# A change to a kernel

A Trainium2 kernel in raw Bass for eight cores. Each change is traced through the code before it is run; then its result is given, and at the end why.

## The inputs

From the reference program:

~~~python
kernel_name = 'mk_adj_preln_d2_adj_r2_28f679'
~~~

The reference program's inputs, by name, type and shape, before any split over the cores:

~~~text
x: float32 [3327, 512]
adj: float32 [3327, 3327]
L0_gnn_weight: float32 [512, 512]
L0_gnn_bias: float32 [512]
L1_gnn_rel_pair_index: int32 [10000, 2]
L1_gnn_Wq: float32 [512, 512]
L1_gnn_bq: float32 [512]
L1_gnn_Wk: float32 [512, 512]
L1_gnn_bk: float32 [512]
~~~

## The kernel

This version passes the check below. Parts that the changes do not touch are left out, as marked.

~~~python
from contextlib import ExitStack
import concourse.bass as bass
import concourse.mybir as mybir
import numpy as np
ALU = mybir.AluOpType
ACT = mybir.ActivationFunctionType
AX = mybir.AxisListType
F32 = mybir.dt.float32
F16 = mybir.dt.float16
BF16 = mybir.dt.bfloat16
I32 = mybir.dt.int32
U32 = mybir.dt.uint32
CORES = 8
P = 128
BANK = 512
N, D = 3327, 512
C = D // P
T = -(-N // P)
NP = T * P
R = -(-N // CORES)
BLOCKS = [(b, min(P, R - b)) for b in range(0, R, P)]
FIRST_ROWS = [min(c * R, N - R) for c in range(CORES)]
HEADS = 8
DK = D // HEADS
PAIRS = 10000
EPS = 1e-5
PARTS = 4
PART_ROWS = P // PARTS
PART_COLS = D // PARTS
assert BLOCKS[-1][1] == PART_ROWS
MASKED = 1e30
SELF_SCORE = 1e-7
GROUP = P
GROUPS = NP // GROUP
H_SCALE = 8.0
ADJ_SCALE = 256.0
G_SCALE = 0.5
W_SCALE = 64.0
def spans(sizes):
    firsts = [sum(sizes[:k]) for k in range(len(sizes))]
    return list(zip(firsts, sizes)), [k for k, n in enumerate(sizes) for _ in range(n)]
LOADS, LOAD_OF = spans([1] * 8 + [2] * 9)
STEPS, STEP_OF = spans([1] * 8 + [2] * 9)
LEAD = 3
COUNTS = {9: (0, 2), 10: (2, 2), 11: (4, 2), 13: (6, 2), 14: (8, 2)}
LATE_COUNTS = [(10, 9), (19, 7)]
CHUNKS = [*COUNTS.values(), *LATE_COUNTS]
RING = 8
H_RING = 4
WARM_UP = 16
W_LOAD = 11
W_STEP = 11
W_OPS = 2
assert (len(STEPS) - W_STEP) * W_OPS == 3 * C
assert all(sum(n for _, n in parts) == T for parts in (LOADS, STEPS, CHUNKS))
def gnn_kernel(nc, dram):
    with ExitStack() as ctx:
        own = {
            "x1": ctx.enter_context(nc.sbuf_tensor("x1_own", [P, len(BLOCKS), D], F32)),
            "h2": ctx.enter_context(nc.sbuf_tensor("h2_own", [P, len(BLOCKS), D], F32)),
            "x1_last": ctx.enter_context(nc.sbuf_tensor("x1_last", [P, PART_COLS], F32)),
            "h2_last": ctx.enter_context(nc.sbuf_tensor("h2_last", [P, PART_COLS], F32)),
            "rstd": ctx.enter_context(nc.sbuf_tensor("rstd_own", [P, len(BLOCKS)], F32)),
            "flag": ctx.enter_context(nc.sbuf_tensor("flag", [1, 1], I32)),
        }
        psum = ctx.enter_context(nc.psum_tensor("psum", [P, 8, BANK], F32))
        own["h2_acc"] = [psum[:, bank, :] for bank in (2, 3, C)]
        stored = [ctx.enter_context(nc.semaphore(f"stored{b}")) for b in range(len(BLOCKS))]
        flag_made = ctx.enter_context(nc.semaphore("flag_made"))
        unpacked = ctx.enter_context(nc.semaphore("unpacked"))
        h2_kept = ctx.enter_context(nc.semaphore("h2_kept"))
        engines = (nc.sync, nc.gpsimd, nc.scalar, nc.vector, nc.tensor)
        finish_rows = own_rows(nc, dram, own, psum, stored, flag_made, ctx)
        for engine in engines:
            engine.br("rows_end")
        with nc.body("general_path"):
            for engine in engines:
                for b in range(len(BLOCKS)):
                    engine.wait_ge(stored[b], 16)
            last = len(BLOCKS) - 1
            for b in range(last):
                nc.vector.tensor_scalar(own["h2"][:, b, :], own["h2_acc"][b], own["rstd"][:, b:b + 1], None, ALU.mult)
            ins = nc.vector.tensor_scalar(own["h2_last"][:], own["h2_last"][:], own["rstd"][:, last:], None, ALU.mult)
            ins.then_inc(h2_kept, 1)
            for engine in engines:
                engine.wait_ge(h2_kept, 1)
            for name in ("x1", "h2"):
                for q in range(PARTS):
                    nc.sync.dma_start(own[name][0:PART_ROWS, len(BLOCKS) - 1, q * PART_COLS:(q + 1) * PART_COLS],
                                      own[name + "_last"][q * PART_ROWS:(q + 1) * PART_ROWS, :]).then_inc(unpacked, 16)
            for engine in engines:
                engine.wait_ge(unpacked, 16 * 2 * PARTS)
            with ExitStack() as full:
                h2_all = full.enter_context(nc.sbuf_tensor("h2_all", [P, T, D], F32))
                kT = full.enter_context(nc.sbuf_tensor("kT", [P, C, NP], F32))
# ... lines 96 to 100 left out
        for engine in engines:
            engine.wait_ge(flag_made, 1)
        ones_found = nc.values_load(own["flag"][0:1, 0:1], min_val=0, max_val=2 * P * T * R,
                                     skip_runtime_bounds_check_because="it is a sum over elements of adj")
        for engine in engines:
            engine.br_cond(ones_found > 0, "general_path", "rows_done")
        nc.switch_bb("rows_done")
        for b in range(len(BLOCKS)):
            nc.sync.wait_ge(stored[b], 16)
def own_rows(nc, dram, own, psum, stored, flag_made, ctx):
    with ExitStack() as buffers:
        def sb(name, shape, dt):
            return buffers.enter_context(nc.sbuf_tensor(name, shape, dt))
        def sem(name):
            return ctx.enter_context(nc.semaphore(name))
        x1, h2, flag = own["x1"], own["h2"], own["flag"]
# ... lines 117 to 122 left out
        g_hi = sb("g_hi", [P, C, R], F16)
        g_lo = sb("g_lo", [P, C, R], F16)
        w_raw = sb("w_raw", [P, C, D], F32)
        w_hi = sb("w_hi", [P, C, D], F16)
        w_lo = sb("w_lo", [P, C, D], F16)
        bias = sb("bias", [P, D], F32)
        rows_out = sb("rows_out", [P, len(BLOCKS) - 1, D], F32)
        x1_last, h2_last = own["x1_last"], own["h2_last"]
        bias_last = sb("bias_last", [P, PART_COLS], F32)
        rows_last = sb("rows_last", [P, PART_COLS], F32)
        spread_last = sb("spread_last", [P, 6], F32)
        own_part = sb("own_part", [P, PARTS, 6], F32)
        spread_parts = sb("spread_parts", [P, PARTS + 1, 6], F32)
        same_row = sb("same_row", [P, P], F32)
        SETS = T + len(BLOCKS)
        bn6 = sb("bn6", [P, SETS, 2, 6], F32)
        mv = sb("mv", [P, SETS, 2], F32)
        turn = sb("turn", [P, T, 2], F32)
        rstd = sb("rstd", [P, T], F32)
        line = sb("line", [P, T, 2], F32)
        minus_mean = sb("minus_mean", [P, len(BLOCKS)], F32)
        rstd_own = own["rstd"]
        minus_half = sb("minus_half", [P, max(n for _, n in STEPS)], F32)
# ... lines 146 to 152 left out
        h32 = [psum[:, C + k, :] for k in range(H_RING)]
        flag_acc = psum[0:1, 0, 0:1]
        h2_acc = own["h2_acc"]
        LAST = len(BLOCKS) - 1
        ROW_ORDER = [0, 1, LAST, 2]
        PLACE = {b: k for k, b in enumerate(ROW_ORDER)}
        HALF_COLS = [slice(0, D // 2), slice(D // 2, D)]
        HALF_ROWS = [slice(0, R // 2), slice(R // 2, R)]
        last_product = psum[:, C + LAST, 0:PART_COLS]
        spread_acc = psum[:, 1, 0:(PARTS + 1) * 6]
        def part(q):
            return slice(q * PART_ROWS, (q + 1) * PART_ROWS), slice(q * PART_COLS, (q + 1) * PART_COLS)
        def product(b):
            return psum[:, C + b, :]
        x_in = [sem(f"x_in{g}") for g in range(len(LOADS))]
        adj_in = [sem(f"adj_in{g}") for g in range(len(LOADS))]
        w_in = sem("w_in")
        bias_in = sem("bias_in")
        last_in = sem("last_in")
        part_zeroed = sem("part_zeroed")
        own_part_made = sem("own_part_made")
# ... lines 174 to 179 left out
        var_done = sem("var_done")
        eps_zeroed = sem("eps_zeroed")
        eps_laid = sem("eps_laid")
        scale_laid = sem("scale_laid")
        mean_turned = sem("mean_turned")
        rstd_done = sem("rstd_done")
# ... lines 186 to 198 left out
        w_hi_made = sem("w_hi_made")
        w_lo_made = sem("w_lo_made")
        bias_added = sem("bias_added")
        product_done = sem("product_done")
        link = sem("dve_link")
        h2_made = sem("h2_made")
        rows_made = [sem(f"rows_made{b}") for b in range(len(BLOCKS))]
        act_counted = sem("act_counted")
        act_warm = sem("act_warm")
        last_done = sem("last_done")
        ones_summed = sem("ones_summed")
        ones_total = sem("ones_total")
        def load_first_x(engine, half):
            cols = HALF_COLS[half]
            engine.dma_start(x[:, 0, cols], dram["x_own"][:, 0, cols]).then_inc(x_in[0], 16)
        def load_first_adj(engine, half):
            cols = HALF_ROWS[half]
            engine.dma_start(adjT[:, 0, cols], dram["adjT_own"][:, 0, cols]).then_inc(adj_in[0], 16)
        def load_x(g):
            first, n = LOADS[g]
            nc.sync.dma_start(x[:, first:first + n, :], dram["x_own"][:, first:first + n, :]).then_inc(x_in[g], 16)
        def load_adj(g):
            first, n = LOADS[g]
            nc.sync.dma_start(adjT[:, first:first + n, :], dram["adjT_own"][:, first:first + n, :]
                              ).then_inc(adj_in[g], 16)
        def sync_loads(sp):
# ... lines 225 to 235 left out
            for q in range(PARTS):
                of, cols = part(q)
                sp.dma_start(x1_last[of, :], dram["x_own"][0:PART_ROWS, LAST, cols]).then_inc(last_in, 16)
                sp.dma_start(bias_last[of, :], dram["b0"].rearrange("(a d) -> a d", a=1)[:, cols].broadcast_to(
                    [PART_ROWS, PART_COLS])).then_inc(last_in, 16)
        def store_block(engine, b):
            first, rows = BLOCKS[b]
            engine.wait_ge(rows_made[b], 1)
            engine.dma_start(dram["out"][first:first + rows, :], rows_out[0:rows, b, :]).then_inc(stored[b], 16)
        def sync_stores(sp):
            store_block(sp, 0)
            first, rows = BLOCKS[-1]
            sp.wait_ge(rows_made[LAST], 1)
            sp.dma_start(dram["out"][first:first + rows, :].rearrange("r (q j) -> q r j", q=PARTS), rows_last[:]
                         ).then_inc(stored[LAST], 16)
            store_block(sp, 1)
        def scales(pool, s):
            t, n = STEPS[s]
            of = slice(t, t + n)
            pool.wait_ge(var_done, s + 1)
            nc.gpsimd.tensor_scalar(turn[:, of, 1], mv[:, of, 0], -H_SCALE, 1.0, ALU.mult, ALU.mult
                                    ).then_inc(mean_turned, 1)
            nc.gpsimd.tensor_tensor(rstd[:, of], mv[:, of, 1], minus_half[:, 0:n], ALU.pow).then_inc(rstd_done, 1)
            pool.wait_ge(mean_turned, s + 1)
            pool.wait_ge(rstd_done, s + 1)
            nc.gpsimd.tensor_tensor(line[:, of, :], turn[:, of, :],
                                    rstd[:, of].rearrange("p (n a) -> p n a", a=1).broadcast_to([P, n, 2]), ALU.mult
                                    ).then_inc(stat_done, 1)
        def row_scales(pool, b):
            pool.wait_ge(var_done, len(STEPS) + PLACE[b] + 1)
            if b < LAST:
                nc.gpsimd.tensor_scalar(minus_mean[:, b:b + 1], mv[:, T + b, 0:1], -1.0, 1.0, ALU.mult, ALU.mult
                                        ).then_inc(mean_turned, 1)
            nc.gpsimd.tensor_tensor(rstd_own[:, b:b + 1], mv[:, T + b, 1:2], minus_half[:, 0:1], ALU.pow
                                    ).then_inc(rstd_done, 1)
        def pool_tiles(pool):
            def split_weight(k, part):
                if part == 0:
                    pool.wait_ge(w_in, 16)
                    nc.gpsimd.tensor_scalar(w_raw[:, k, :], w_raw[:, k, :], W_SCALE, 1.0, ALU.mult, ALU.mult
                                            ).then_inc(w_scaled, 1)
                elif part == 1:
                    pool.wait_ge(w_scaled, k + 1)
                    nc.gpsimd.tensor_scalar(w_hi[:, k, :], w_raw[:, k, :], 1.0, 1.0, ALU.mult, ALU.mult
                                            ).then_inc(w_hi_made, 1)
                else:
                    pool.wait_ge(w_hi_made, k + 1)
                    nc.gpsimd.tensor_tensor(w_lo[:, k, :], w_raw[:, k, :], w_hi[:, k, :], ALU.subtract
                                            ).then_inc(w_lo_made, 1)
            nc.gpsimd.memset(minus_half[:], -0.5).then_inc(half_made, 1)
            nc.gpsimd.memset(same_row[:], 0.0).then_inc(same_row_made, 1)
            for k, d in enumerate(range(1 - PARTS, PARTS)):
                pool.wait_ge(same_row_made, k + 1)
                nc.gpsimd.affine_select(out=same_row[:], in_=same_row[:], compare_op=ALU.not_equal, fill=1.0,
                                        base=d * PART_ROWS, pattern=[[-1, P]], channel_multiplier=1
                                        ).then_inc(same_row_made, 1)
            nc.gpsimd.memset(turn[:, :, 0], H_SCALE).then_inc(scale_laid, 1)
            pool.wait_ge(half_made, 1)
            pool.wait_ge(scale_laid, 1)
            for s in range(len(STEPS)):
                scales(pool, s)
                for i in range((s - W_STEP) * W_OPS, (s - W_STEP + 1) * W_OPS):
                    if i >= 0:
                        split_weight(i // 3, i % 3)
            pool.wait_ge(bias_in, 16)
            for b in range(LAST):
                nc.gpsimd.tensor_tensor(x1[:, b, :], x[:, b, :], bias[:], ALU.add).then_inc(bias_added, 1)
            pool.wait_ge(last_in, 16 * 2 * PARTS)
            nc.gpsimd.tensor_tensor(x1_last[:], x1_last[:], bias_last[:], ALU.add).then_inc(bias_added, 1)
        def pool_rows(pool):
            for b in ROW_ORDER:
                row_scales(pool, b)
        act_counts = [0]
        def count_ones(act, chunk):
            first, n = chunk
            if act_counts[0] > 0:
                act.wait_ge(act_counted, act_counts[0])
            k = CHUNKS.index(chunk)
            nc.scalar.activation(sign[:, 0:n, :], adjT[:, first:first + n, :], ACT.Sign, bias=minus_limit[:],
                                 accum_out=ones_seen[:, k:k + 1]).then_inc(act_counted, 1)
            act_counts[0] += 1
        def act_tiles(act):
            def make_h(t):
                act.wait_ge(stat_done, STEP_OF[t] + 1)
                if t >= H_RING:
                    act.wait_ge(h_lo_made, STEP_OF[t - H_RING] + 1)
                nc.scalar.activation(h32[t % H_RING], x[:, t, :], ACT.Relu, bias=line[:, t, 1:2],
                                     scale=line[:, t, 0:1]).then_inc(h_made, 1)
            def ring_free(t, n):
                if t >= RING:
                    act.wait_ge(tile_used, STEP_OF[t + n - 1 - RING] + 1)
            def h_high(s):
                t, n = STEPS[s]
                ring_free(t, n)
                act.wait_ge(h_made, t + n - 1)
                bank, slot = C + t % H_RING, t % RING
                nc.scalar.activation(h_hi[:, slot:slot + n, :], psum[:, bank:bank + n, :], ACT.Copy
                                     ).then_inc(h_hi_made, 1)
            def adj_high(s):
                t, n = STEPS[s]
                ring_free(t, n)
                for g in range(LOAD_OF[t], LOAD_OF[t + n - 1] + 1):
                    act.wait_ge(adj_in[g], 16 if g > 0 else 16 * len(HALF_ROWS))
                slot = t % RING
                nc.scalar.activation(a_hi[:, slot:slot + n, :], adjT[:, t:t + n, :], ACT.Copy,
                                     scale=ADJ_SCALE).then_inc(a_hi_made, 1)
            load_first_x(act, 1)
            load_first_adj(act, 1)
            act.wait_ge(constants, 1)
            nc.scalar.activation(sign[:, 0, 0:1], ones[:], ACT.Copy)
            adj_high(0)
            act.wait_ge(stat_done, 1)
            nc.scalar.activation(h_hi[:, 0, :], x[:, 0, :], ACT.Relu, bias=line[:, 0, 1:2],
                                 scale=line[:, 0, 0:1]).then_inc(h_hi_made, 1)
# ... lines 350 to 356 left out
                    count_ones(act, COUNTS[s])
            count_ones(act, LATE_COUNTS[0])
            for c in range(C):
                act.wait_ge(g_done, c + 1)
                nc.scalar.activation(g_hi[:, c, :], g_acc[c], ACT.Copy,
                                     scale=G_SCALE / (ADJ_SCALE * H_SCALE)).then_inc(g_hi_made, 1)
        def act_rows(act):
            act.wait_ge(act_counted, len(CHUNKS) - 1)
            nc.scalar.activation(sign[:, 0, 0:1], ones[:], ACT.Copy).then_inc(act_warm, 1)
            act.wait_ge(act_warm, 1)
            for b in range(LAST):
                act.wait_ge(mean_turned, len(STEPS) + b + 1)
                nc.scalar.activation(h2_acc[b], x1[:, b, :], ACT.Relu, bias=minus_mean[:, b:b + 1]).then_inc(h2_made, 1)
                if b == 0:
                    count_ones(act, LATE_COUNTS[1])
            store_block(act, LAST - 1)
        def dve_tiles(dve):
            def x_spread(t):
                dve.wait_ge(x_in[LOAD_OF[t]], 16 if t > 0 else 16 * len(HALF_COLS))
                nc.vector.bn_stats(bn6[:, t, 0, :], x[:, t, :]).then_inc(spread_done, 1)
            def x_variances(s):
                first, n = STEPS[s]
                dve.wait_ge(spread_done, first + n)
                for k in range(first, first + n):
                    ins = nc.vector.bn_aggr(mv[:, k, :], bn6[:, k].rearrange("p a n -> p (a n)"))
                ins.then_inc(var_done, 1)
            def adj_low(s):
                t, n = STEPS[s]
                slot = t % RING
                dve.wait_ge(a_hi_made, s + 1)
                nc.vector.scalar_tensor_tensor(out=a_lo[:, slot:slot + n, :], in0=adjT[:, t:t + n, :],
                                               scalar=ADJ_SCALE, in1=a_hi[:, slot:slot + n, :], op0=ALU.mult,
                                               op1=ALU.subtract).then_inc(a_lo_made, 1)
            def first_h():
                dve.wait_ge(stat_done, 1)
                nc.vector.tensor_scalar(h32[0], x[:, 0, :], mv[:, 0, 0:1], line[:, 0, 0:1], ALU.subtract, ALU.mult
                                        ).then_inc(first_h_made, 1)
            def first_h_low():
                dve.wait_ge(h_hi_made, 1)
                dve.wait_ge(first_h_made, 1)
                nc.vector.scalar_tensor_tensor(out=h_lo[:, 0, :], in0=h32[0], scalar=0.0, in1=h_hi[:, 0, :],
                                               op0=ALU.max, op1=ALU.subtract).then_inc(h_lo_made, 1)
            def h_low(s):
                t, n = STEPS[s]
                bank, slot = C + t % H_RING, t % RING
                dve.wait_ge(h_hi_made, s + 1)
                dve.wait_ge(h_made, t + n - 1)
                nc.vector.tensor_tensor(h_lo[:, slot:slot + n, :], psum[:, bank:bank + n, :],
                                        h_hi[:, slot:slot + n, :], ALU.subtract).then_inc(h_lo_made, 1)
            nc.vector.memset(zeros[:], 0.0).then_inc(zeros_made, 1)
            nc.vector.memset(ones[:], 1.0)
            nc.vector.memset(minus_limit[:], 2.0 ** -24 - 1.0).then_inc(constants, 1)
            nc.vector.memset(bn6[:, :, 1, :], 0.0).then_inc(eps_zeroed, 1)
            nc.vector.memset(spread_parts[:, PARTS, :], 0.0).then_inc(eps_zeroed, 1)
            nc.vector.memset(own_part[:], 0.0).then_inc(part_zeroed, 1)
            dve.wait_ge(eps_zeroed, 2)
            nc.vector.memset(bn6[:, :, 1, 2], EPS * D)
            nc.vector.memset(spread_parts[:, PARTS, 2:3], EPS * D / PARTS).then_inc(eps_laid, 1)
            dve.wait_ge(part_zeroed, 1)
            for q in range(PARTS):
                ins = nc.vector.memset(own_part[part(q)[0], q, :], 1.0)
            ins.then_inc(own_part_made, 1)
            x_spread(0)
            dve.wait_ge(eps_laid, 1)
# ... lines 421 to 445 left out
        def dve_rows(dve):
            links = [0]
            def linked(ins):
                links[0] += 1
                ins.then_inc(link, 1)
                dve.wait_ge(link, links[0])
            def add_product(b):
                linked(nc.vector.scalar_tensor_tensor(out=x1[:, b, :], in0=product(b), scalar=1.0 / (G_SCALE * W_SCALE),
                                                      in1=x1[:, b, :], op0=ALU.mult, op1=ALU.add))
            def row_variances(b):
                dve.wait_ge(product_done, b + 1)
                add_product(b)
                linked(nc.vector.bn_stats(bn6[:, T + b, 0, :], x1[:, b, :]))
                nc.vector.bn_aggr(mv[:, T + b, :], bn6[:, T + b].rearrange("p a n -> p (a n)")).then_inc(var_done, 1)
            def add_rows(b):
                dve.wait_ge(h2_made, b + 1)
                dve.wait_ge(rstd_done, len(STEPS) + PLACE[b] + 1)
                nc.vector.scalar_tensor_tensor(out=rows_out[:, b, :], in0=h2_acc[b], scalar=rstd_own[:, b:b + 1],
                                               in1=x1[:, b, :], op0=ALU.mult, op1=ALU.add).then_inc(rows_made[b], 1)
            for c in range(C):
                dve.wait_ge(g_hi_made, c + 1)
                nc.vector.scalar_tensor_tensor(out=g_lo[:, c, :], in0=g_acc[c], scalar=G_SCALE / (ADJ_SCALE * H_SCALE),
                                               in1=g_hi[:, c, :], op0=ALU.mult,
                                               op1=ALU.subtract).then_inc(g_lo_made, 1)
            dve.wait_ge(bias_added, len(BLOCKS))
            row_variances(0)
            dve.wait_ge(last_done, 1)
            linked(nc.vector.scalar_tensor_tensor(out=x1_last[:], in0=last_product, scalar=1.0 / (G_SCALE * W_SCALE),
                                                  in1=x1_last[:], op0=ALU.mult, op1=ALU.add))
            linked(nc.vector.bn_stats(spread_last[:], x1_last[:]))
            dve.wait_ge(own_part_made, 1)
            nc.vector.tensor_tensor(spread_parts[:, 0:PARTS, :],
                                    spread_last[:].rearrange("p (a n) -> p a n", a=1).broadcast_to([P, PARTS, 6]),
                                    own_part[:], ALU.mult).then_inc(parts_spread, 1)
            add_rows(0)
            row_variances(1)
            dve.wait_ge(parts_joined, 1)
            nc.vector.bn_aggr(mv[:, T + LAST, :], spread_acc).then_inc(var_done, 1)
            dve.wait_ge(var_done, len(STEPS) + PLACE[LAST] + 1)
            linked(nc.vector.tensor_scalar(h2_last[:], x1_last[:], mv[:, T + LAST, 0:1], 0.0, ALU.subtract, ALU.max))
            row_variances(2)
            dve.wait_ge(act_counted, len(CHUNKS))
            nc.vector.tensor_reduce(ones_of_row[:], ones_seen[:], AX.X, ALU.add).then_inc(ones_summed, 1)
            dve.wait_ge(rstd_done, len(STEPS) + PLACE[LAST] + 1)
            nc.vector.scalar_tensor_tensor(out=rows_last[:], in0=h2_last[:], scalar=rstd_own[:, LAST:], in1=x1_last[:],
                                           op0=ALU.mult, op1=ALU.add).then_inc(rows_made[LAST], 1)
            add_rows(1)
            add_rows(2)
            dve.wait_ge(ones_total, 1)
            nc.vector.tensor_scalar(flag[0:1, 0:1], flag_acc, float(P * T * R), None, ALU.add).then_inc(flag_made, 1)
        def pe_products(pe):
            def times_high(t, c):
                hi = h_hi[:, t % RING, c * P:(c + 1) * P]
                nc.tensor.matmul(g_acc[c], hi, a_hi[:, t % RING, :], start=(t == 0), stop=False)
                nc.tensor.matmul(g_acc[c], hi, a_lo[:, t % RING, :], start=False, stop=False)
            def times_low(t, c):
                return nc.tensor.matmul(g_acc[c], h_lo[:, t % RING, c * P:(c + 1) * P], a_hi[:, t % RING, :],
                                        start=False, stop=(t == T - 1))
# ... lines 504 to 506 left out
            for s, (t, n) in enumerate(STEPS[:-1]):
# ... lines 508 to 513 left out
                for k in range(t, t + n):
                    for c in range(C):
                        mm = times_low(k, c)
                mm.then_inc(tile_used, 1)
            t, n = STEPS[-1]
            pe.wait_ge(h_hi_made, len(STEPS))
            pe.wait_ge(a_lo_made, len(STEPS))
            for c in range(C):
                for k in range(t, t + n):
                    times_high(k, c)
                if c == 0:
                    pe.wait_ge(h_lo_made, len(STEPS))
                for k in range(t, t + n):
                    mm = times_low(k, c)
                mm.then_inc(g_done, 1)
            pe.wait_ge(w_lo_made, C)
            def first_times_weight():
                of = slice(*BLOCKS[0])
                for k in range(C):
                    pe.wait_ge(g_hi_made, k + 1)
                    nc.tensor.matmul(product(0), g_hi[:, k, of], w_hi[:, k, :], start=(k == 0), stop=False)
                    nc.tensor.matmul(product(0), g_hi[:, k, of], w_lo[:, k, :], start=False, stop=False)
                    pe.wait_ge(g_lo_made, k + 1)
                    mm = nc.tensor.matmul(product(0), g_lo[:, k, of], w_hi[:, k, :], start=False, stop=(k == C - 1))
                mm.then_inc(product_done, 1)
            def high_times_weight(b):
                first, rows = BLOCKS[b]
                for k in range(C):
                    hi = g_hi[:, k, first:first + rows]
                    nc.tensor.matmul(product(b), hi, w_hi[:, k, :], start=(k == 0), stop=False)
                    nc.tensor.matmul(product(b), hi, w_lo[:, k, :], start=False, stop=False)
            def low_times_weight(b):
                first, rows = BLOCKS[b]
                for k in range(C):
                    mm = nc.tensor.matmul(product(b), g_lo[:, k, first:first + rows], w_hi[:, k, :], start=False,
                                          stop=(k == C - 1))
                mm.then_inc(product_done, 1)
            first_times_weight()
            first, rows = BLOCKS[LAST]
            for k in range(C):
                for g, w in ((g_hi, w_hi), (g_hi, w_lo), (g_lo, w_hi)):
                    for q in range(PARTS):
                        of, cols = part(q)
                        mm = nc.tensor.matmul(last_product[of, :], g[:, k, first:first + rows], w[:, k, cols],
                                              start=(k == 0 and w is w_hi and g is g_hi),
                                              stop=(k == C - 1 and g is g_lo))
            mm.then_inc(last_done, 1)
            high_times_weight(1)
            low_times_weight(1)
            pe.wait_ge(same_row_made, 2 * PARTS)
            pe.wait_ge(parts_spread, 1)
            nc.tensor.matmul(spread_acc, same_row[:], spread_parts[:].rearrange("p q n -> p (q n)"), start=True, stop=True
                             ).then_inc(parts_joined, 1)
            high_times_weight(2)
            low_times_weight(2)
            pe.wait_ge(constants, 1)
            pe.wait_ge(ones_summed, 1)
            nc.tensor.matmul(flag_acc, ones_of_row[:], ones[:], start=True, stop=True).then_inc(ones_total, 1)
        sync_loads(nc.sync)
        pool_tiles(nc.gpsimd)
        act_tiles(nc.scalar)
        dve_tiles(nc.vector)
        pe_products(nc.tensor)
        def finish_rows():
            sync_stores(nc.sync)
            pool_rows(nc.gpsimd)
            act_rows(nc.scalar)
            dve_rows(nc.vector)
        return finish_rows
def all_keys(nc, dram, psum, h2_all, kT):
    HALF = T // 2
    assert T % 2 == 0
    with ExitStack() as ctx:
        def sb(name, shape, dt):
            return ctx.enter_context(nc.sbuf_tensor(name, shape, dt))
        def sem(name):
            return ctx.enter_context(nc.semaphore(name))
# ... lines 591 to 596 left out
        bias = sb("all_bias", [P, D], F32)
# ... lines 598 to 601 left out
        mv = sb("all_mv", [P, 2], F32)
        var_eps = sb("all_var_eps", [P, 1], F32)
        minus_mean = sb("all_minus_mean", [P, 1], F32)
# ... lines 605 to 617 left out
        var_done = sem("all_var_done")
# ... lines 619 to 626 left out
        h2_made = sem("all_h2_made")
# ... lines 628 to 633 left out
        def _(sp):
# ... lines 635 to 637 left out
            sp.dma_start(bk[:], dram["bk"]).then_inc(inputs_in, 16)
            sp.dma_start(bias[:], dram["b0"].rearrange("(a d) -> a d", a=1).broadcast_to([P, D])).then_inc(inputs_in, 16)
            for j in range(GROUPS):
                for half in range(2):
                    if j + half > 0:
                        sp.wait_ge(half_used, 2 * j + half)
                    sp.dma_start(adjT[:], dram["adjT_all"][j, :, half * HALF:(half + 1) * HALF, :]).then_inc(half_in, 16)
                for t in range(j * GROUP // P, (j + 1) * GROUP // P):
                    if t > 0:
                        sp.wait_ge(h2_made, t)
                    sp.dma_start(row[:], dram["x_all"][:, t, :]).then_inc(row_in, 16)
        @block.gpsimd
        def _(pool):
# ... lines 651 to 656 left out
            def step(ins):
                steps[0] += 1
                ins.then_inc(pool_step, 1)
                pool.wait_ge(pool_step, steps[0])
            pool.wait_ge(ident_made, 1)
            for s in range(2 * T):
                pool.wait_ge(var_done, s + 1)
                nc.gpsimd.tensor_scalar(minus_mean[:], mv[:, 0:1], -1.0, 1.0, ALU.mult, ALU.mult)
                step(nc.gpsimd.tensor_scalar(var_eps[:], mv[:, 1:2], EPS, 1.0, ALU.add, ALU.mult))
                if s > 0:
                    if s <= T:
                        pool.wait_ge(h_made, s)
                    else:
                        pool.wait_ge(h2_made, s - T)
                step(nc.gpsimd.tensor_tensor(rstd[:], var_eps[:], minus_half[:], ALU.pow))
                nc.gpsimd.tensor_tensor(nmr[:], minus_mean[:], rstd[:], ALU.mult).then_inc(stat_done, 1)
        @block.scalar
        def _(act):
            for t in range(T):
                act.wait_ge(stat_done, t + 1)
                nc.scalar.activation(h[:, t, :], h[:, t, :], ACT.Relu, bias=nmr[:], scale=rstd[:]).then_inc(h_made, 1)
            for j in range(GROUPS):
                act.wait_ge(half_used, 2 * (j + 1))
                if j > 0:
                    act.wait_ge(row_done, j * GROUP // P)
                for c in range(C):
                    ins = nc.scalar.activation(gT[:, c, :], g_acc[c], ACT.Copy)
                ins.then_inc(g_kept, 1)
                for t in range(j * GROUP // P, (j + 1) * GROUP // P):
                    act.wait_ge(stat_done, T + t + 1)
                    nc.scalar.activation(h2_all[:, t, :], row[:], ACT.Relu, bias=nmr[:], scale=rstd[:]).then_inc(h2_made, 1)
                    act.wait_ge(h2_turned, t + 1)
                    if t > 0:
                        act.wait_ge(k_done, t)
                    nc.scalar.activation(h2T[:].rearrange("p c n -> p (c n)"), turned, ACT.Copy).then_inc(h2T_kept, 1)
        @block.vector
        def _(dve):
            def spreads(values, s):
                nc.vector.bn_stats(bn6[:], values).then_inc(spread, 1)
                dve.wait_ge(spread, s + 1)
                if s > 0:
                    dve.wait_ge(stat_done, s)
                nc.vector.bn_aggr(mv[:], bn6[:]).then_inc(var_done, 1)
                dve.wait_ge(var_done, s + 1)
            dve.wait_ge(x_in, 16)
            for t in range(T):
                spreads(h[:, t, :], t)
            dve.wait_ge(inputs_in, 16 * 4)
            for t in range(T):
                dve.wait_ge(row_in, 16 * (t + 1))
                nc.vector.tensor_tensor(row[:], row[:], bias[:], ALU.add).then_inc(x_added, 1)
                dve.wait_ge(x_added, t + 1)
                dve.wait_ge(row_done, t + 1)
                nc.vector.tensor_tensor(row[:], row_acc, row[:], ALU.add).then_inc(x1_made, 1)
                dve.wait_ge(x1_made, t + 1)
                spreads(row[:], T + t)
# ... lines 713 to 718 left out
        def _(pe):
# ... lines 720 to 722 left out
            for j in range(GROUPS):
                if j > 0:
                    pe.wait_ge(g_kept, j)
                for half in range(2):
                    pe.wait_ge(half_in, 16 * (2 * j + half + 1))
                    for c in range(C):
                        for n in range(HALF):
                            t = half * HALF + n
                            mm = nc.tensor.matmul(g_acc[c], h[:, t, c * P:(c + 1) * P], adjT[:, n, :], start=(t == 0),
                                                  stop=(t == T - 1))
                    mm.then_inc(half_used, 1)
                pe.wait_ge(g_kept, j + 1)
                for n in range(GROUP // P):
# ... lines 736 to 738 left out
                    for k in range(C):
                        mm = nc.tensor.matmul(row_acc, gT[:, k, n * P:(n + 1) * P], w0[:, k, :], start=(k == 0),
                                              stop=(k == C - 1))
                    mm.then_inc(row_done, 1)
                    pe.wait_ge(h2_made, t + 1)
                    if t > 0:
                        pe.wait_ge(h2T_kept, t)
                    for c in range(C):
                        mm = nc.tensor.transpose(turned[:, c * P:(c + 1) * P], h2_all[:, t, c * P:(c + 1) * P], ident[:])
                    mm.then_inc(h2_turned, 1)
                    pe.wait_ge(h2T_kept, t + 1)
                    if t > 0:
                        pe.wait_ge(k_kept, t)
                    for c in range(C):
                        for k in range(C):
                            mm = nc.tensor.matmul(k_acc[:, c * P:(c + 1) * P], wkT[:, k, c * P:(c + 1) * P], h2T[:, k, :],
                                                  start=(k == 0), stop=(k == C - 1))
                    mm.then_inc(k_done, 1)
def attention(nc, dram, own, psum, h2_all, kT, stored):
    ENTRY_ROWS = max(r for r in range(1, P + 1) if PAIRS % r == 0)
    ENTRY_COLS = PAIRS // ENTRY_ROWS
    COLS = [(c, min(BANK, NP - c)) for c in range(0, NP, BANK)]
    BATCHES = [(j, min(BANK // P, T - j)) for j in range(0, T, BANK // P)]
    assert R * N + PAIRS < 1 << 24
    with ExitStack() as ctx:
        def sb(name, shape, dt):
            return ctx.enter_context(nc.sbuf_tensor(name, shape, dt))
        def sem(name):
            return ctx.enter_context(nc.semaphore(name))
        x1, h2 = own["x1"], own["h2"]
# ... lines 769 to 787 left out
        listed_dram = nc.dram_tensor("listed_pairs", [R * N + PAIRS, 1], F32).ap()
        listed_rows = listed_dram[0:R * N, :].rearrange("(r c) a -> r (c a)", c=N)
        turned, q_acc, out_acc = psum[:, 0, :], psum[:, 1, :], psum[:, 4, :]
        def dots(head, k):
            return psum[:, 2 + (head * len(COLS) + k) % 2, :]
# ... lines 793 to 814 left out
        product_done = sem("att_product_done")
# ... lines 816 to 819 left out
        def _(sp):
# ... lines 821 to 829 left out
            for b, (first, rows) in enumerate(BLOCKS):
# ... lines 831 to 834 left out
                sp.wait_ge(result_made, b + 1)
                sp.wait_ge(stored[b], 16)
                sp.dma_start(dram["out"][first:first + rows, :], result[0:rows, :]).then_inc(result_stored, 16)
            sp.wait_ge(result_stored, 16 * len(BLOCKS))
# ... lines 839 to 858 left out
        @block.scalar
        def _(act):
            for b, (first, rows) in enumerate(BLOCKS):
                for head in range(HEADS):
                    act.wait_ge(top_made, b * HEADS + head + 1)
                    nc.scalar.activation(score[0:rows, :], score[0:rows, :], ACT.Exp, bias=minus_top[0:rows], scale=1.0,
                                         accum_out=total[0:rows]).then_inc(exp_done, 1)
        @block.vector
        def _(dve):
            links = [0]
            def linked(ins):
                links[0] += 1
                ins.then_inc(link, 1)
                dve.wait_ge(link, links[0])
            last = BLOCKS[-1][1]
            nc.vector.tensor_scalar(h2[0:last, len(BLOCKS) - 1, :], h2[0:last, len(BLOCKS) - 1, :], 0.0, None,
                                    ALU.max).then_inc(rectified, 1)
            nc.vector.memset(bias_of[:], 0.0)
            nc.vector.memset(scale_of[:], 0.0).then_inc(zeroed, 1)
# ... lines 878 to 992 left out
def build_program():
    nc = bass.Bass("TRN2", target_bir_lowering=False)
    shapes = {
        "x_own": ([P, T, D], F32), "adjT_own": ([P, T, R], F32), "w0": ([P, C, D], F32), "b0": ([D], F32),
        "x_all": ([P, T, D], F32), "adjT_all": ([GROUPS, P, T, GROUP], F32), "adj_own": ([R, N], F32),
        "own_nodes": ([P, len(BLOCKS) + 1], I32), "pairs": ([PAIRS, 2], I32), "wqT": ([P, C, D], F32),
        "bq": ([P, C], F32), "wkT": ([P, C, D], F32), "bk": ([P, C], F32),
    }
    dram = {n: nc.dram_tensor(n, s, dt, kind="ExternalInput").ap() for n, (s, dt) in shapes.items()}
    dram["out"] = nc.dram_tensor("out", [R, D], F32, kind="ExternalOutput").ap()
    gnn_kernel(nc, dram)
    return nc
def by_partition(a):
    return np.ascontiguousarray(a.reshape(-1, P, a.shape[1]).transpose(1, 0, 2))
# ... lines 1007 to 1022 left out
    for first in FIRST_ROWS:
# ... lines 1024 to 1033 left out
~~~

## The check

Each version is built for the chip and then run in the instruction-level simulator with its race detector on. The run must end, and the outputs must be finite and agree with the reference within bounds. A version can fail by a data race, a semaphore race, a deadlock, NaN or inf, wrong values, a read of memory that it has not written, or a refusal by the build. The simulator fills memory that was never written with NaN and refuses most reads of bytes that still belong to an earlier tile.

## Change 1, to the kernel above

~~~diff
--- before.py
+++ after.py
@@ -45,6 +45,7 @@
 COUNTS = {9: (0, 2), 10: (2, 2), 11: (4, 2), 13: (6, 2), 14: (8, 2)}
 LATE_COUNTS = [(10, 9), (19, 7)]
 CHUNKS = [*COUNTS.values(), *LATE_COUNTS]
+STORES = [1, 1, 2, 1]
 RING = 8
 H_RING = 4
 WARM_UP = 16
@@ -64,7 +65,7 @@
             "flag": ctx.enter_context(nc.sbuf_tensor("flag", [1, 1], I32)),
         }
         psum = ctx.enter_context(nc.psum_tensor("psum", [P, 8, BANK], F32))
-        own["h2_acc"] = [psum[:, bank, :] for bank in (2, 3, C)]
+        own["h2_acc"] = [own["h2"][:, 0, :], psum[:, 3, :], psum[:, C, :]]
         stored = [ctx.enter_context(nc.semaphore(f"stored{b}")) for b in range(len(BLOCKS))]
         flag_made = ctx.enter_context(nc.semaphore("flag_made"))
         unpacked = ctx.enter_context(nc.semaphore("unpacked"))
@@ -76,7 +77,7 @@
         with nc.body("general_path"):
             for engine in engines:
                 for b in range(len(BLOCKS)):
-                    engine.wait_ge(stored[b], 16)
+                    engine.wait_ge(stored[b], STORES[b] * 16)
             last = len(BLOCKS) - 1
             for b in range(last):
                 nc.vector.tensor_scalar(own["h2"][:, b, :], own["h2_acc"][b], own["rstd"][:, b:b + 1], None, ALU.mult)
@@ -106,7 +107,7 @@
             engine.br_cond(ones_found > 0, "general_path", "rows_done")
         nc.switch_bb("rows_done")
         for b in range(len(BLOCKS)):
-            nc.sync.wait_ge(stored[b], 16)
+            nc.sync.wait_ge(stored[b], STORES[b] * 16)
 def own_rows(nc, dram, own, psum, stored, flag_made, ctx):
     with ExitStack() as buffers:
         def sb(name, shape, dt):
@@ -136,6 +137,7 @@
         same_row = sb("same_row", [P, P], F32)
         SETS = T + len(BLOCKS)
         bn6 = sb("bn6", [P, SETS, 2, 6], F32)
+        bn6_halves = sb("bn6_halves", [P, 3, 6], F32)
         mv = sb("mv", [P, SETS, 2], F32)
         turn = sb("turn", [P, T, 2], F32)
         rstd = sb("rstd", [P, T], F32)
@@ -156,14 +158,18 @@
         LAST = len(BLOCKS) - 1
         ROW_ORDER = [0, 1, LAST, 2]
         PLACE = {b: k for k, b in enumerate(ROW_ORDER)}
+        H2_PLACE = PLACE
         HALF_COLS = [slice(0, D // 2), slice(D // 2, D)]
         HALF_ROWS = [slice(0, R // 2), slice(R // 2, R)]
         last_product = psum[:, C + LAST, 0:PART_COLS]
         spread_acc = psum[:, 1, 0:(PARTS + 1) * 6]
         def part(q):
             return slice(q * PART_ROWS, (q + 1) * PART_ROWS), slice(q * PART_COLS, (q + 1) * PART_COLS)
+        HALF_BANKS = [C + 2, 2]
         def product(b):
             return psum[:, C + b, :]
+        def half_product(half):
+            return psum[:, HALF_BANKS[half], 0:D // 2]
         x_in = [sem(f"x_in{g}") for g in range(len(LOADS))]
         adj_in = [sem(f"adj_in{g}") for g in range(len(LOADS))]
         w_in = sem("w_in")
@@ -202,6 +208,7 @@
         product_done = sem("product_done")
         link = sem("dve_link")
         h2_made = sem("h2_made")
+        rows_scaled = sem("rows_scaled")
         rows_made = [sem(f"rows_made{b}") for b in range(len(BLOCKS))]
         act_counted = sem("act_counted")
         act_warm = sem("act_warm")
@@ -242,13 +249,19 @@
             first, rows = BLOCKS[b]
             engine.wait_ge(rows_made[b], 1)
             engine.dma_start(dram["out"][first:first + rows, :], rows_out[0:rows, b, :]).then_inc(stored[b], 16)
+        def store_half(engine, half):
+            first, rows = BLOCKS[2]
+            cols = HALF_COLS[half]
+            engine.wait_ge(rows_made[2], half + 1)
+            engine.dma_start(dram["out"][first:first + rows, cols], rows_out[0:rows, 2, cols]).then_inc(stored[2], 16)
         def sync_stores(sp):
             store_block(sp, 0)
-            first, rows = BLOCKS[-1]
+            first, rows = BLOCKS[LAST]
             sp.wait_ge(rows_made[LAST], 1)
             sp.dma_start(dram["out"][first:first + rows, :].rearrange("r (q j) -> q r j", q=PARTS), rows_last[:]
                          ).then_inc(stored[LAST], 16)
             store_block(sp, 1)
+            store_half(sp, 1)
         def scales(pool, s):
             t, n = STEPS[s]
             of = slice(t, t + n)
@@ -263,9 +276,8 @@
                                     ).then_inc(stat_done, 1)
         def row_scales(pool, b):
             pool.wait_ge(var_done, len(STEPS) + PLACE[b] + 1)
-            if b < LAST:
-                nc.gpsimd.tensor_scalar(minus_mean[:, b:b + 1], mv[:, T + b, 0:1], -1.0, 1.0, ALU.mult, ALU.mult
-                                        ).then_inc(mean_turned, 1)
+            nc.gpsimd.tensor_scalar(minus_mean[:, b:b + 1], mv[:, T + b, 0:1], -1.0, 1.0, ALU.mult, ALU.mult
+                                    ).then_inc(mean_turned, 1)
             nc.gpsimd.tensor_tensor(rstd_own[:, b:b + 1], mv[:, T + b, 1:2], minus_half[:, 0:1], ALU.pow
                                     ).then_inc(rstd_done, 1)
         def pool_tiles(pool):
@@ -303,8 +315,20 @@
             pool.wait_ge(last_in, 16 * 2 * PARTS)
             nc.gpsimd.tensor_tensor(x1_last[:], x1_last[:], bias_last[:], ALU.add).then_inc(bias_added, 1)
         def pool_rows(pool):
-            for b in ROW_ORDER:
-                row_scales(pool, b)
+            row_scales(pool, 0)
+            pool.wait_ge(h2_made, H2_PLACE[0] + 1)
+            pool.wait_ge(rstd_done, len(STEPS) + PLACE[0] + 1)
+            nc.gpsimd.tensor_scalar(rows_out[:, 0, :], h2_acc[0], rstd_own[:, 0:1], None, ALU.mult).then_inc(rows_scaled, 1)
+            pool.wait_ge(rows_scaled, 1)
+            nc.gpsimd.tensor_tensor(rows_out[:, 0, :], rows_out[:, 0, :], x1[:, 0, :], ALU.add).then_inc(rows_made[0], 1)
+            row_scales(pool, 1)
+            row_scales(pool, LAST)
+            pool.wait_ge(h2_made, H2_PLACE[LAST] + 1)
+            pool.wait_ge(rstd_done, len(STEPS) + PLACE[LAST] + 1)
+            nc.gpsimd.tensor_scalar(rows_last[:], h2_last[:], rstd_own[:, LAST:], None, ALU.mult).then_inc(rows_scaled, 1)
+            pool.wait_ge(rows_scaled, 2)
+            nc.gpsimd.tensor_tensor(rows_last[:], rows_last[:], x1_last[:], ALU.add).then_inc(rows_made[LAST], 1)
+            row_scales(pool, 2)
         act_counts = [0]
         def count_ones(act, chunk):
             first, n = chunk
@@ -360,16 +384,20 @@
                 act.wait_ge(g_done, c + 1)
                 nc.scalar.activation(g_hi[:, c, :], g_acc[c], ACT.Copy,
                                      scale=G_SCALE / (ADJ_SCALE * H_SCALE)).then_inc(g_hi_made, 1)
+        def rectify(act, out, of, b):
+            act.wait_ge(mean_turned, len(STEPS) + PLACE[b] + 1)
+            nc.scalar.activation(out, of, ACT.Relu, bias=minus_mean[:, b:b + 1]).then_inc(h2_made, 1)
         def act_rows(act):
             act.wait_ge(act_counted, len(CHUNKS) - 1)
             nc.scalar.activation(sign[:, 0, 0:1], ones[:], ACT.Copy).then_inc(act_warm, 1)
             act.wait_ge(act_warm, 1)
-            for b in range(LAST):
-                act.wait_ge(mean_turned, len(STEPS) + b + 1)
-                nc.scalar.activation(h2_acc[b], x1[:, b, :], ACT.Relu, bias=minus_mean[:, b:b + 1]).then_inc(h2_made, 1)
-                if b == 0:
-                    count_ones(act, LATE_COUNTS[1])
-            store_block(act, LAST - 1)
+            rectify(act, h2_acc[0], x1[:, 0, :], 0)
+            count_ones(act, LATE_COUNTS[1])
+            rectify(act, h2_acc[1], x1[:, 1, :], 1)
+            rectify(act, h2_last[:], x1_last[:], LAST)
+            for cols in HALF_COLS:
+                rectify(act, h2_acc[2][:, cols], x1[:, 2, cols], 2)
+            store_half(act, 0)
         def dve_tiles(dve):
             def x_spread(t):
                 dve.wait_ge(x_in[LOAD_OF[t]], 16 if t > 0 else 16 * len(HALF_COLS))
@@ -408,9 +436,11 @@
             nc.vector.memset(minus_limit[:], 2.0 ** -24 - 1.0).then_inc(constants, 1)
             nc.vector.memset(bn6[:, :, 1, :], 0.0).then_inc(eps_zeroed, 1)
             nc.vector.memset(spread_parts[:, PARTS, :], 0.0).then_inc(eps_zeroed, 1)
+            nc.vector.memset(bn6_halves[:, 2, :], 0.0).then_inc(eps_zeroed, 1)
             nc.vector.memset(own_part[:], 0.0).then_inc(part_zeroed, 1)
-            dve.wait_ge(eps_zeroed, 2)
+            dve.wait_ge(eps_zeroed, 3)
             nc.vector.memset(bn6[:, :, 1, 2], EPS * D)
+            nc.vector.memset(bn6_halves[:, 2, 2:3], EPS * D)
             nc.vector.memset(spread_parts[:, PARTS, 2:3], EPS * D / PARTS).then_inc(eps_laid, 1)
             dve.wait_ge(part_zeroed, 1)
             for q in range(PARTS):
@@ -457,11 +487,12 @@
                 add_product(b)
                 linked(nc.vector.bn_stats(bn6[:, T + b, 0, :], x1[:, b, :]))
                 nc.vector.bn_aggr(mv[:, T + b, :], bn6[:, T + b].rearrange("p a n -> p (a n)")).then_inc(var_done, 1)
-            def add_rows(b):
-                dve.wait_ge(h2_made, b + 1)
+            def add_rows(b, cols, half):
+                dve.wait_ge(h2_made, H2_PLACE[b] + half + 1)
                 dve.wait_ge(rstd_done, len(STEPS) + PLACE[b] + 1)
-                nc.vector.scalar_tensor_tensor(out=rows_out[:, b, :], in0=h2_acc[b], scalar=rstd_own[:, b:b + 1],
-                                               in1=x1[:, b, :], op0=ALU.mult, op1=ALU.add).then_inc(rows_made[b], 1)
+                nc.vector.scalar_tensor_tensor(out=rows_out[:, b, cols], in0=h2_acc[b][:, cols],
+                                               scalar=rstd_own[:, b:b + 1], in1=x1[:, b, cols], op0=ALU.mult,
+                                               op1=ALU.add).then_inc(rows_made[b], 1)
             for c in range(C):
                 dve.wait_ge(g_hi_made, c + 1)
                 nc.vector.scalar_tensor_tensor(out=g_lo[:, c, :], in0=g_acc[c], scalar=G_SCALE / (ADJ_SCALE * H_SCALE),
@@ -477,20 +508,21 @@
             nc.vector.tensor_tensor(spread_parts[:, 0:PARTS, :],
                                     spread_last[:].rearrange("p (a n) -> p a n", a=1).broadcast_to([P, PARTS, 6]),
                                     own_part[:], ALU.mult).then_inc(parts_spread, 1)
-            add_rows(0)
             row_variances(1)
             dve.wait_ge(parts_joined, 1)
             nc.vector.bn_aggr(mv[:, T + LAST, :], spread_acc).then_inc(var_done, 1)
-            dve.wait_ge(var_done, len(STEPS) + PLACE[LAST] + 1)
-            linked(nc.vector.tensor_scalar(h2_last[:], x1_last[:], mv[:, T + LAST, 0:1], 0.0, ALU.subtract, ALU.max))
-            row_variances(2)
+            for half, cols in enumerate(HALF_COLS):
+                dve.wait_ge(product_done, 2 + half + 1)
+                linked(nc.vector.scalar_tensor_tensor(out=x1[:, 2, cols], in0=half_product(half),
+                                                      scalar=1.0 / (G_SCALE * W_SCALE), in1=x1[:, 2, cols],
+                                                      op0=ALU.mult, op1=ALU.add))
+                linked(nc.vector.bn_stats(bn6_halves[:, half, :], x1[:, 2, cols]))
+            nc.vector.bn_aggr(mv[:, T + 2, :], bn6_halves[:].rearrange("p a n -> p (a n)")).then_inc(var_done, 1)
             dve.wait_ge(act_counted, len(CHUNKS))
             nc.vector.tensor_reduce(ones_of_row[:], ones_seen[:], AX.X, ALU.add).then_inc(ones_summed, 1)
-            dve.wait_ge(rstd_done, len(STEPS) + PLACE[LAST] + 1)
-            nc.vector.scalar_tensor_tensor(out=rows_last[:], in0=h2_last[:], scalar=rstd_own[:, LAST:], in1=x1_last[:],
-                                           op0=ALU.mult, op1=ALU.add).then_inc(rows_made[LAST], 1)
-            add_rows(1)
-            add_rows(2)
+            add_rows(1, slice(0, D), 0)
+            for half, cols in enumerate(HALF_COLS):
+                add_rows(2, cols, half)
             dve.wait_ge(ones_total, 1)
             nc.vector.tensor_scalar(flag[0:1, 0:1], flag_acc, float(P * T * R), None, ALU.add).then_inc(flag_made, 1)
         def pe_products(pe):
@@ -548,6 +580,15 @@
                     mm = nc.tensor.matmul(product(b), g_lo[:, k, first:first + rows], w_hi[:, k, :], start=False,
                                           stop=(k == C - 1))
                 mm.then_inc(product_done, 1)
+            def half_times_weight(half):
+                first, rows = BLOCKS[2]
+                of, cols = slice(first, first + rows), HALF_COLS[half]
+                for k in range(C):
+                    nc.tensor.matmul(half_product(half), g_hi[:, k, of], w_hi[:, k, cols], start=(k == 0), stop=False)
+                    nc.tensor.matmul(half_product(half), g_hi[:, k, of], w_lo[:, k, cols], start=False, stop=False)
+                    mm = nc.tensor.matmul(half_product(half), g_lo[:, k, of], w_hi[:, k, cols], start=False,
+                                          stop=(k == C - 1))
+                mm.then_inc(product_done, 1)
             first_times_weight()
             first, rows = BLOCKS[LAST]
             for k in range(C):
@@ -564,8 +605,8 @@
             pe.wait_ge(parts_spread, 1)
             nc.tensor.matmul(spread_acc, same_row[:], spread_parts[:].rearrange("p q n -> p (q n)"), start=True, stop=True
                              ).then_inc(parts_joined, 1)
-            high_times_weight(2)
-            low_times_weight(2)
+            for half in range(len(HALF_COLS)):
+                half_times_weight(half)
             pe.wait_ge(constants, 1)
             pe.wait_ge(ones_summed, 1)
             nc.tensor.matmul(flag_acc, ones_of_row[:], ones[:], start=True, stop=True).then_inc(ones_total, 1)
~~~

### Trace

1. Hunks in the diff's order.
- `STORES = [1, 1, 2, 1]`, used in the waits on `stored[b]` in `general_path` and `rows_done`.
- `own["h2_acc"]`: block 0 goes from PSUM bank 2 to SBUF `h2[:, 0, :]`; blocks 1 and 2 stay in banks 3 and 4.
- New SBUF `bn6_halves` [P, 3, 6]; `H2_PLACE = PLACE`; `HALF_BANKS = [6, 2]`; `half_product`; semaphore `rows_scaled`.
- `store_half`: two column stores of block 2, half 0 from ACT and half 1 from SP, on `stored[2]`.
- `row_scales` writes `minus_mean` for LAST too; `pool_rows` finishes block 0 and LAST on Pool.
- `rectify` on ACT: blocks 0, 1, LAST, then block 2 by halves.
- DVE: `eps_zeroed` reaches 3, `add_rows` takes columns, block 2 variance goes by halves, and `add_rows(0)`, the `h2_last` op and the `rows_last` op are removed.
- PE: `half_times_weight` replaces the two block 2 functions.

2. Constants: R = 416, `BLOCKS` = (0,128), (128,128), (256,128), (384,32), LAST = 3. `len(STEPS)` = 17. PLACE is {0:0, 1:1, 3:2, 2:3}.

3. Do the statistic counts agree? DVE raises `var_done` to 18 (block 0), 19 (block 1), 20 (LAST) and 21 (block 2). Pool waits 17 + PLACE + 1 in the order 0, 1, LAST, 2, which gives 18, 19, 20, 21. `mean_turned` and `rstd_done` step through the same values on Pool. `rectify` waits `mean_turned` at 18, 19, 20, 21, 21. `minus_mean` has four columns, so column 3 exists. The counts agree.

4. `h2_made` on ACT: block 0 gives 1, block 1 gives 2, LAST gives 3, the halves of block 2 give 4 and 5. Pool waits 1 and 3. DVE waits 2 for `add_rows(1, slice(0, D), 0)`, then 3+0+1 = 4 and 3+1+1 = 5. These match too.

5. Can the longer Pool chain close a cycle? Pool's wait for `h2_made` 1 needs ACT's `rectify` of 0, which needs `mean_turned` 18, raised by Pool just before. Pool's wait for 3 needs ACT past `count_ones` and `rectify` of 1 (19, raised) and LAST (20, raised just before). DVE reaches `var_done` 20 and 21 without waiting on Pool, and PE's halves do not wait on ACT rows. After that, DVE's `act_counted` 7 needs only `count_ones(act, LATE_COUNTS[1])`, which follows `rectify` of 0. No cycle.

6. Are the new Pool operands legal? `h2_acc[0]`, `h2_last`, `x1`, `x1_last`, `rows_out` and `rows_last` are all SBUF, so the ban on GpSimd in PSUM is respected. The calls `tensor_scalar(..., rstd_own[:, 0:1], None, ALU.mult)` differ from the other printed Pool calls, which pass a second scalar 1.0. The same form is used on `nc.vector`; the Trainium skill does not say that Pool refuses it. This remains a small uncertainty.

7. Pool's data: `rstd_own` is read after `rstd_done` 18 or 20. The product is written under `rows_scaled`, and the add waits 1 and then 2. `x1[:, 0, :]` was finished by DVE's linked `add_product(0)`, ahead of `var_done` 18. `x1_last` was finished by a linked op before `var_done` 20, so ACT's read through `mean_turned` 20 is ordered. Every first read has its writer.

8. PE: `product_done` is 1, 2, then 3 and 4 for the halves; DVE waits `2 + half + 1` = 3 and 4. Half 1 lands in bank 2, the old `g_acc[2]` assuming `g_acc[c]` is bank c, whose setup is not printed. ACT and DVE readers of it finished before `pe.wait_ge(g_lo_made, k + 1)` at k = 3 in `first_times_weight`. The old ACT user of bank 2, `h2_acc[0]`, moved to SBUF. DVE reads bank 6 while PE fills bank 2, which are different banks. Each half is one group with `start` at k = 0, and 256 fp32 columns fit one bank. PE is clean here.

9. Block 2 statistics: `bn_stats` of 256 columns fills `bn6_halves` 0 and 1, each linked. Entry 2 is zero except element 2 = EPS * D. Total count 512 makes that +EPS in the variance, as in `bn6`. `dve.wait_ge(eps_zeroed, 3)` covers the three zeroing memsets, and `eps_laid` comes from the later instruction on the in-order DVE queue. The values are right.

10. Stores: `rows_made[2]` becomes 1 and 2 on DVE; ACT's half 0 waits 1, SP's half 1 waits 2. The DRAM columns are disjoint. `stored[2]` receives 16 twice and is read at 32. The remaining `sp.wait_ge(stored[b], 16)` in attention follows `general_path`, where SP already waited 32. Two DMAs share the semaphore, yet the first consuming wait takes the full total, so the shared-count warning in the Trainium skill's "DMA: Bandwidth & Descriptors" does not bite.

11. General path: `h2[:, 0, :]` is now scaled in place, after every engine waited on `stored[b]`. That store follows Pool's last read. `h2_last` now comes from ACT and is finished before `rows_made[LAST]`. Ordered.

12. PSUM banks in the row phase. ACT writes bank 3 whole for block 1, and DVE reads it after `h2_made` 2. For block 2 ACT runs `for cols in HALF_COLS: rectify(act, h2_acc[2][:, cols], x1[:, 2, cols], 2)`. `h2_acc[2]` is `psum[:, C, :]`, bank 4: half 0 is columns 0 to 255, half 1 is columns 256 to 511 of the same 2 KiB bank, on all 128 partitions. Old readers of bank 4 (`add_product(0)`) are long done.

13. Is DVE's read of half 0 kept from ACT's write of half 1? `add_rows(2, cols, 0)` waits `h2_made` 4, raised by the first half alone, and `rstd_done` 21, raised by Pool. It then reads `h2_acc[b][:, cols]` in bank 4. ACT's second `rectify` waits only `mean_turned` 21, already met. ACT waits for nothing from DVE between the halves, and DVE waits 5 only for its second half. So ACT's write of bank 4 and DVE's read of bank 4 are unordered. The addresses are disjoint, but the Trainium skill's "PSUM — Partial Sum Buffer" states that two engines on one bank and quadrant collide even on disjoint columns, and asks for guarding by bank × quadrant.

14. Could `add_rows(1, ...)` before it hide this? It delays DVE by one 512-column instruction, but it is no semaphore edge from ACT's half 1. Under the old code DVE waited for the single block 2 write, so the bank changed hands once. The gap is new.

15. Weighing: counts, values, space (72 bytes more) and waits hold. The fault found is the bank 4 conflict between `rectify` of half 1 on ACT and `add_rows(2, ..., 0)` on DVE, absent any ordering edge. A Pool operand form refusal ranks below it, with nothing printed to support it. The left-out parts of `act_tiles`, `dve_tiles` and `pe_products` do not add a wait between these instructions. The forecast is a data race by PSUM bank conflict, with some doubt whether the run's timing or the detector's granularity exposes it.

Verdict before the run: it fails with a data race (chance of passing: 24 in 100).

### Result

The version failed with a data race.

~~~text
PsumBankConflict: PSUM bank conflict (core 0): DVE READ(psum) and the earlier Activation WRITE(psum) both use PSUM bank 4, partitions 0-31, and nothing orders them: the earlier instruction is Activation instruction #79 and engine DVE is only synchronized with Activation instructions through #78.
Prior Instruction I-8488 : ACT Activation out=[dt.float32@psum_set+2304:[[4096, 128], [1, 256]]] in=[dt.float32@x1_own_set+1280:[[2048, 128], [1, 256]], dt.float32@minus_mean_set+2:[[4, 128], [1, 1]], 1, 0] func=ActivationFunctionType.Relu  update:S[h2_made]++1
Current Instruction I-8539 : DVE TensorScalarPtr out=[dt.float32@rows_out_set+1024:[[1536, 128], [1, 256]]] in=[dt.float32@psum_set+2048:[[4096, 128], [1, 256]], dt.float32@rstd_own_set+2:[[4, 128], [1, 1]], dt.float32@x1_own_set+1024:[[2048, 128], [1, 256]]] op0=AluOpType.mult reverse0=False op1=AluOpType.add reverse1=False apply_transpose=False is_tensor_scalar_addr=False is_scalar_tensor_tensor=True is_tensor_tensor_scan=False negate_second_output=False  update:S[rows_made2]++1
~~~

## Trying a fix

Step 13 found this fault: ACT #79, `I-8488`, writes bank 4 at offset 2304, while DVE `I-8539` reads offset 2048, synchronized only through #78. Moving block 2's rectified rows out of PSUM to free SBUF `h2[:, 2, :]` keeps the halves overlapping, where a wait would not.

~~~diff
--- before.py
+++ after.py
@@ -66,5 +66,5 @@
         }
         psum = ctx.enter_context(nc.psum_tensor("psum", [P, 8, BANK], F32))
-        own["h2_acc"] = [own["h2"][:, 0, :], psum[:, 3, :], psum[:, C, :]]
+        own["h2_acc"] = [own["h2"][:, 0, :], psum[:, 3, :], own["h2"][:, 2, :]]
         stored = [ctx.enter_context(nc.semaphore(f"stored{b}")) for b in range(len(BLOCKS))]
         flag_made = ctx.enter_context(nc.semaphore("flag_made"))
~~~

ACT's half 1 and DVE's half 0 now touch disjoint SBUF columns, where no bank rule applies. `h2_made` 4 and 5 still order each read, and no count or space total moves. The general path scales `h2[:, 2, :]` in place, as it does block 0, after `stored[2]` reaches 32. Bank 3 is written whole and read after `h2_made` 2. The remaining risk is a second fault in the new Pool chain or in left-out lines. Chance of passing: 88 in 100.

The patched version passed the check.

The run confirms that the bank conflict is gone and that no second fault follows in the simulator; the patched version was not run on a chip. The patch cures the fault: ACT writes block 2's rows to SBUF, the halves still overlap, and no wait is added. It gives up bank 4 as the place for those rows. Making `add_rows(2, cols, 0)` wait for the second half would also order the pair, but lose that overlap.

## Why change 1 failed

The deciding rule, in the message and in the Trainium skill's "PSUM — Partial Sum Buffer", is that two engines need an order for one bank and quadrant, whatever the columns.

In the original kernel one ACT instruction wrote the whole of block 2, and `dve.wait_ge(h2_made, b + 1)` covered it.

A chip would be harmed if the two accesses overlapped: for a write against a read the page measures the `PSUM_COLLISION` error and mostly wrong data in the read, while a write that collides only with a read landed intact. That overlap on this kernel is not run.

The trace in hindsight. The forecast before the run was right. Step 13 decided it, with step 12 giving the bank.

Step 5 has a false sentence: "DVE reaches `var_done` 20 and 21 without waiting on Pool". `dve_rows` has `dve.wait_ge(bias_added, len(BLOCKS))`, a wait for 4 from Pool. Those increments stand in `pool_tiles`, ahead of `pool_rows`, so there is still no cycle.

Step 8 assumes `g_acc[c]` is bank c, which is not printed. Step 15 speaks for left-out parts, but `act_rows` and `dve_rows` are printed whole and hold both instructions.

The doubt in step 6 about the Pool operand form is settled: the patched version keeps those calls and passes.

To carry over. When one write to a PSUM bank is split into pieces that another engine consumes one by one, check that each piece's reader is ordered against the writes of the other pieces in the same bank and quadrant, even where the columns are disjoint.
